# A change to a kernel

A Trainium2 kernel in raw Bass. Each change is traced through the code before it is run; then its result is given, and at the end why.

## The inputs

The reference program's inputs, by name, type and shape:

~~~text
L0_attn_x: float32 [2, 4096, 256]
L0_attn_Wq: float32 [256, 256]
L0_attn_Wk: float32 [256, 256]
L0_attn_Wv: float32 [256, 256]
L0_attn_Walpha: float32 [256, 16]
L0_attn_Wbeta: float32 [256, 16]
L0_attn_A_log: float32 [16]
L0_attn_dt_bias: float32 [16]
L0_attn_Wgate: float32 [256, 256]
L0_attn_Wout: float32 [256, 256]
L0_attn_rms_w: float32 [16]
L0_ffn_gate_w: float32 [32, 256]
L0_ffn_gate_b: float32 [32]
L0_ffn_w1: float32 [32, 257, 1024]
L0_ffn_w2: float32 [32, 1025, 256]
L0_c: float32 [2, 256]
L0_wmod: float32 [256, 1536]
L1_attn_q_w: float32 [256, 256]
L1_attn_q_b: float32 [256]
L1_attn_k_w: float32 [256, 256]
L1_attn_k_b: float32 [256]
L1_attn_v_w: float32 [256, 256]
L1_attn_v_b: float32 [256]
L1_attn_pk_w: float32 [256, 256]
L1_attn_pk_b: float32 [256]
L1_attn_pv_w: float32 [256, 256]
L1_attn_pv_b: float32 [256]
L1_ffn_gate_w: float32 [12, 256]
L1_ffn_expert_bias: float32 [12]
L1_ffn_w1: float32 [8, 512, 256]
L1_ffn_w2: float32 [8, 256, 512]
L1_c: float32 [2, 256]
L1_wmod: float32 [256, 1536]
~~~

## The kernel

This version passes the check below. Parts that the changes do not touch are left out, as marked.

~~~python
import concourse.bass as bass
from concourse import mybir
from concourse.alu_op_type import AluOpType as ALU
from contextlib import ExitStack
F32 = mybir.dt.float32
ACT = mybir.ActivationFunctionType
AX = mybir.AxisListType
AP = bass.AP
BATCH, SEQ, DIM = 2, 4096, 256
TOKENS = BATCH * SEQ
P = 128
HALVES = DIM // P
HEADS, HEAD = 16, 16
CHUNK = 16
# ... lines 15 to 17 left out
MODS = 6 * DIM
MOD_SA, MOD_CA, MOD_GA, MOD_SB, MOD_CB, MOD_GB = range(6)
START = 1
def at(signals):
    return signals + START
# ... lines 23 to 41 left out
class Chain:
    def __init__(self, engine, sem, start=0):
        self.engine, self.sem, self.start, self.steps = engine, sem, start, 0
        self.last = (sem, start)
    def wait(self):
        self.engine.wait_ge(self.last[0], at(self.last[1]))
    def done(self, instruction):
        self.steps += 1
        self.last = (self.sem, self.start + self.steps)
        return instruction.then_inc(self.sem, 1)
    def tell(self, instruction, sem, value):
        self.last = (sem, value)
        return instruction.then_inc(sem, 1)
def spread(ap, size):
    return ap.unsqueeze(len(ap.shape)).broadcast_to(list(ap.shape) + [size])
# ... lines 57 to 62 left out
def build_modulation(nc, d):
    with ExitStack() as ctx:
        sb = lambda name, shape: ctx.enter_context(nc.sbuf_tensor(name, shape, F32))
        sem = Semaphores(nc, ctx, "")
# ... lines 67 to 69 left out
        rows = sb("mod_rows", [BATCH, 2, MODS])
        tmp = sb("mod_tmp", [BATCH, 2, 2, DIM])
        out_ps = ctx.enter_context(nc.psum_tensor("mod_ps", [BATCH, 2, 4 * 512], F32))
# ... lines 73 to 75 left out
        with nc.Block() as block:
            @block.sync
            def _(sync):
# ... lines 79 to 82 left out
                for l in range(2):
                    for b in range(BATCH):
                        for g in range(GROUPS_PER_BATCH):
                            sync.dma_start(d["mod"][l, b * GROUPS_PER_BATCH + g:b * GROUPS_PER_BATCH + g + 1, :],
                                           rows[b:b + 1, l, :]).then_inc(stored, 16)
                all_steps = d["mod_steps"].shape[0]
                for step in range(all_steps):
                    b = step * BATCH // all_steps
                    sync.dma_start(d["mod_steps"][step:step + 1, :], rows[b:b + 1, 1, :]).then_inc(stored, 16)
                sync.wait_ge(stored, at(16 * (2 * GROUPS + all_steps)))
            @block.scalar
            def _(act):
# ... lines 95 to 97 left out
                for l in range(2):
                    ins = act.copy(rows[:, l, :], out_ps[:, l, 0:MODS])
                    ins.then_inc(copied, 1)
# ... lines 101 to 110 left out
            def _(vec):
# ... lines 112 to 117 left out
                for m in (MOD_GA, MOD_GB):
# ... lines 119 to 125 left out
                    ins = vec.tensor_tensor(part[:, :, m, :], tmp[:, 0], tmp[:, 1], ALU.mult)
                    if m == MOD_GB:
                        seq.tell(ins, gated, 1)
                    else:
                        seq.done(ins)
def layernorm_moments(vec, seq, x, stats, moments, scale_shift, tiles, variances_ready, variances_value):
# ... lines 132 to 145 left out
    seq.tell(vec.scalar_tensor_tensor(var, total, 1.0 / DIM, gap, ALU.mult, ALU.add), variances_ready, variances_value)
def layernorm_scale(vec, seq, x, moments, scale_shift, tiles, rooted, rooted_value, out=None):
# ... lines 148 to 151 left out
    for j in range(tiles):
        seq.done(vec.tensor_scalar(out[:, j, :], x[:, j, :], moments[:, 0, j:j + 1], scale_shift[:, 0, j:j + 1],
                                   ALU.subtract, ALU.mult))
def layernorm_steps(vec, seq, x, stats, moments, scale_shift, tiles, rooted, rooted_value, variances_ready, variances_value, out=None):
    layernorm_moments(vec, seq, x, stats, moments, scale_shift, tiles, variances_ready, variances_value)
    layernorm_scale(vec, seq, x, moments, scale_shift, tiles, rooted, rooted_value, out)
PROJ = 4 * DIM + 2 * HEADS
AB = 2 * HEADS
TILE_CHUNKS = P // CHUNK
TILES_OF_GROUP = CHUNK
TILES = TOKENS // P
PAIRS = CHUNK * CHUNK * HEADS
UNITS, WIDTH = 4, 64
QUAD = P // UNITS
def unit_column(u):
    return (u % HALVES) * P + (u // HALVES) * WIDTH
def unit_rows(dram, u, chunk, count):
    return dram[u, :, bass.ds(chunk, count), :].rearrange("t c f -> c t f")
def tile_rows(dram, tile):
    return dram[tile * P:(tile + 1) * P, :]
def build_delta_chunks(nc, d, gamma_last):
    T = CHUNK
    LN = 4
    LAST_A = TILES + 3
    B_AT, C_LAG = TILES_OF_GROUP + 4, TILES_OF_GROUP + 20
    GAMMA_AT = 6
    ITERATIONS = TILES + C_LAG + 1
    PAIR_ROW = 2 * PAIRS // T
    V, K, Q = 0, DIM, 2 * DIM
    with ExitStack() as ctx:
        sb = lambda name, shape: ctx.enter_context(nc.sbuf_tensor("dc_" + name, shape, F32))
        ps = lambda name, shape: ctx.enter_context(nc.psum_tensor("dc_" + name, shape, F32))
        sem = Semaphores(nc, ctx, "dc_")
        both = range(2)
        weights = sb("weights", [P, HALVES, PROJ])
        ident = sb("ident", [P, P])
# ... lines 188 to 194 left out
        scale = sb("scale", [P, 2, LN])
        hT = [sb(f"hT{i}", [P, HALVES, P]) for i in both]
        rows = [sb(f"rows{i}", [P, 4 * DIM]) for i in range(3)]
# ... lines 198 to 212 left out
        Z, AZ, EZ, SQ, W2, ACC, DT, ALPHA, BETA, GAMMA = range(10)
        last = sb("last", [P, HEADS, HEAD])
# ... lines 215 to 217 left out
        blocks = [sb(f"blocks{i}", [P, HEADS, 2, T]) for i in both]
# ... lines 219 to 225 left out
        consts, cleared, rate_ready = map(sem, ("consts", "cleared", "rate_ready"))
        x_in = [sem(f"x_in{i}") for i in both]
        order, order_b, var_ready, rooted, h_ready, turned, hT_ready = map(sem, ("order", "order_b", "var_ready", "rooted", "h_ready", "turned", "hT_ready"))
        vk_done, vk_copied, ab_done, ab_copied, qg_done, rows_ready = map(sem, ("vk_done", "vk_copied", "ab_done", "ab_copied", "qg_done", "rows_ready"))
        squared, small_ready, t2_done, qkT_ready, paired, half_ready, selected = map(sem, (
# ... lines 231 to 234 left out
        b_in, b_small_in, norms_rooted, beta_ready, z_ready, z_abs, z_exp, dt_ready, alpha_ready = map(sem, (
            "b_in", "b_small_in", "norms_rooted", "beta_ready", "z_ready", "z_abs", "z_exp", "dt_ready", "alpha_ready"))
        last_ready, last_turned, last_copied, fac_ready, solved, qkd_ready = map(sem, (
            "last_ready", "last_turned", "last_copied", "fac_ready", "solved", "qkd_ready"))
        fac_out, inverse_out, qkd_out = map(sem.from_zero, ("fac_out", "inverse_out", "qkd_out"))
        c_in = [sem(f"c_in{i}") for i in range(3)]
        blocks_ready, sides_ready, scaled, tile_solved, vw_copied = map(sem, ("blocks_ready", "sides_ready", "scaled", "tile_solved", "vw_copied"))
        out_done = [sem.from_zero(f"out_done{i}") for i in both]
        CONSTS = 16 * (5 + 4 * BATCH)
# ... lines 244 to 247 left out
        with nc.Block() as block:
            @block.sync
            def _(sync):
                def load_x(q):
                    if q >= 2:
                        sync.wait_ge(turned, at((q - 1) * LN))
# ... lines 254 to 267 left out
                def load_tile(c):
# ... lines 269 to 277 left out
                    sync.dma_start(c_rows[i][:, :], tile_rows(d["rows"], c)[:, 0:3 * DIM]).then_inc(c_in[i], 16)
                load_x(0)
                sync.dma_start(weights[:, :, :], d["w_proj"].rearrange("(k p) n -> p k n", p=P)).then_inc(consts, 16)
                sync.dma_start(ident[:, :], d["ident"]).then_inc(consts, 16)
# ... lines 282 to 301 left out
            def _(pool):
                def store_tile(n):
                    pool.wait_ge(rows_ready, at(n + 1))
                    pool.dma_start(tile_rows(d["rows"], n), rows[n % 3][:, :]).then_inc(rows_out[n % 3], 16)
# ... lines 306 to 313 left out
                for n in range(ITERATIONS):
# ... lines 315 to 322 left out
                    if m == TILES_OF_GROUP - 2:
                        pool.wait_ge(solved, at(g + 1))
# ... lines 325 to 337 left out
            def _(pe):
                pe.wait_ge(consts, at(CONSTS))
                def turn(n):
# ... lines 341 to 348 left out
                    mm.then_inc(turned, 1)
# ... lines 350 to 385 left out
                def turn_last(g, solves):
                    pe.wait_ge(last_ready, at(g + 1))
# ... lines 388 to 427 left out
            def _(act):
                act.wait_ge(consts, at(CONSTS))
                act.activation(rate[:, 1, :], rate[:, 0, :], ACT.Exp).then_inc(rate_ready, 1)
                def root(q):
                    act.wait_ge(var_ready, at(q + 1))
                    act.activation(scale[:, 1, :], scale[:, 0, :], ACT.Sqrt).then_inc(rooted, 1)
                def copy_turned(n):
                    act.wait_ge(turned, at(n + 1))
# ... lines 436 to 439 left out
                    for k in range(HALVES):
                        ins = act.activation(hT[n % 2][:, k, :], t1_ps[:, k * P:(k + 1) * P], ACT.Identity, bias=mod_T[:, b, 0, k:k + 1], scale=mod_T[:, b, 1, k:k + 1])
                    ins.then_inc(hT_ready, 1)
                def copy_vk(n):
# ... lines 444 to 448 left out
                    act.copy(rows[n % 3][:, 0:2 * DIM], rows_ps[:, :]).then_inc(vk_copied, 1)
                def copy_ab(n):
# ... lines 451 to 453 left out
                    act.copy(small_row[n % 2][:, 0:AB], t1_ps[:, 2 * P:2 * P + AB]).then_inc(ab_copied, 1)
                def copy_qkT(n):
# ... lines 456 to 459 left out
                    for par in range(2):
                        ins = act.activation(kz[n % 2][:, par, :, :].rearrange("p k t -> p (k t)"), t2_ps[:, 2 * P:4 * P], ACT.Copy, scale=parity[:, par:par + 1])
                    ins.then_inc(qkT_ready, 1)
                def copy_qg(n):
                    act.wait_ge(qg_done, at(n + 1))
                    act.copy(rows[n % 3][:, 2 * DIM:4 * DIM], rows_ps[:, :]).then_inc(rows_ready, 1)
                def square(n):
# ... lines 467 to 469 left out
                    act.activation(squares[n % 2][:, :], rows[n % 3][:, K:K + 2 * DIM], ACT.Square).then_inc(squared, 1)
                def take_first_half(m):
# ... lines 472 to 474 left out
                    act.activation(first_half[:, :].rearrange("p (n t) -> p n t", t=T), pair_ps[:, :, :].rearrange("p r (n c t) -> p (r n) c t", c=2, t=T)[:, :, 0, :],
                                   ACT.Copy, scale=parity[:, 0:1]).then_inc(half_ready, 1)
                def row(n):
                    return steps[:, n, :]
                def make_blocks(c):
# ... lines 480 to 482 left out
                    for par in range(2):
                        ins = act.activation(blocks[c % 2][:, :, par, :], inverse[c % 3][:, :, :], ACT.Copy, scale=parity[:, par:par + 1])
                    ins.then_inc(blocks_ready, 1)
                def copy_vw(c):
# ... lines 487 to 489 left out
                    act.copy(out[c % 2][:, 0:2 * DIM], solve_ps[:, :]).then_inc(vw_copied, 1)
                root(0)
                copy_turned(0)
                for n in range(ITERATIONS):
# ... lines 494 to 513 left out
                    if m == 1:
# ... lines 515 to 517 left out
                        act.activation(row(EZ), row(AZ), ACT.Exp, scale=-1.0).then_inc(z_exp, 1)
                    if m == 3:
                        act.wait_ge(dt_ready, at(g + 1))
                        act.activation(row(ALPHA), row(DT), ACT.Exp, scale=-1.0).then_inc(alpha_ready, 1)
                    if m == GAMMA_AT:
                        act.wait_ge(last_turned, at(g + 1))
                        act.copy(gamma_last[:, :, g * P:(g + 1) * P], solve_ps[:, 0:2 * P].rearrange("p (k c) -> p k c", k=HALVES)).then_inc(last_copied, 1)
# ... lines 525 to 529 left out
            def _(vec):
                vec.memset(decay[:, :], 0.0).then_inc(cleared, 1)
                vec.wait_ge(cleared, at(1))
                vec.memset(view(decay[:, :], [DIM + 1, T], [T, HEADS]), 1.0).then_inc(cleared, 1)
                vec.wait_ge(cleared, at(2))
                vec.wait_ge(consts, at(CONSTS))
# ... lines 536 to 546 left out
                def sum_squares(n):
# ... lines 548 to 550 left out
                    vec.tensor_reduce(small_row[n % 2][:, AB:2 * AB], squares[n % 2][:, :].rearrange("p (h e) -> p h e", e=HEAD), AX.X, ALU.add).then_inc(small_ready, 1)
                def select(m):
# ... lines 553 to 555 left out
                    for r in range(4):
# ... lines 557 to 559 left out
                        ins = vec.scalar_tensor_tensor(to, second, parity[:, 1:2], first, ALU.mult, ALU.add)
                    ins.then_inc(selected, 1)
                def heads(ap):
# ... lines 563 to 573 left out
                def sm(n):
                    return steps[:, n, :].rearrange("p (t h) -> p t h", t=T)
# ... lines 576 to 585 left out
                def invert_norms(g):
# ... lines 587 to 591 left out
                    seq_b.done(vec.tensor_scalar(roots[:, :, HEADS:AB], roots[:, :, HEADS:AB], HEAD ** -0.5, None, ALU.mult))
                def soft_plus(g):
                    vec.wait_ge(z_exp, at(g + 1))
                    seq_b.wait()
                    seq_b.done(vec.tensor_scalar(sm(SQ), sm(EZ), 2.0, None, ALU.add))
                    seq_b.wait()
                    seq_b.done(vec.reciprocal(sm(SQ), sm(SQ)))
                    seq_b.wait()
                    seq_b.done(vec.tensor_tensor(sm(SQ), sm(EZ), sm(SQ), ALU.mult))
                    seq_b.wait()
                    seq_b.done(vec.tensor_tensor(sm(W2), sm(SQ), sm(SQ), ALU.mult))
                    seq_b.wait()
                    seq_b.done(vec.tensor_scalar(sm(ACC), sm(W2), 1.0 / 15.0, None, ALU.mult))
                    for n in (13, 11, 9, 7, 5, 3):
                        seq_b.wait()
                        seq_b.done(vec.scalar_tensor_tensor(sm(ACC), sm(ACC), 1.0 / n, sm(W2), ALU.add, ALU.mult))
                    seq_b.wait()
                    seq_b.done(vec.scalar_tensor_tensor(sm(ACC), sm(ACC), 1.0, sm(SQ), ALU.add, ALU.mult))
                    seq_b.wait()
                    seq_b.done(vec.tensor_scalar(sm(Z), sm(Z), 0.0, None, ALU.max))
                    seq_b.wait()
                    seq_b.done(vec.scalar_tensor_tensor(sm(DT), sm(ACC), 2.0, sm(Z), ALU.mult, ALU.add))
                    seq_b.wait()
                    seq_b.tell(vec.tensor_tensor(sm(DT), sm(DT), rate[:, 1:2, :].broadcast_to([P, T, HEADS]), ALU.mult), dt_ready, g + 1)
                def decays(g):
                    vec.wait_ge(alpha_ready, at(g + 1))
                    if g > 0:
                        seq_b.wait()
                        seq_b.done(vec.memset(view(decay[:, :], [DIM + 1, T], [T, HEADS]), 1.0))
                    for lag in range(1, T):
                        seq_b.wait()
                        seq_b.done(vec.tensor_tensor(lag_v(decay, lag), view(decay[:, :], [DIM + 1, T - lag], [T, HEADS], offset=lag - 1),
                                                     sm(ALPHA)[:, lag:T, :], ALU.mult))
                    seq_b.wait()
                    seq_b.done(vec.tensor_tensor(sm(GAMMA), view(decay[:, :], [1, T], [T, HEADS]),
                                                 sm(ALPHA)[:, 0:1, :].broadcast_to([P, T, HEADS]), ALU.mult))
                    seq_b.wait()
                    if g > 0:
                        vec.wait_ge(last_turned, at(g))
                    seq_b.tell(vec.tensor_copy(last[:, :, :], spread(sm(GAMMA)[:, T - 1, :], HEAD)), last_ready, g + 1)
                def factors(g):
                    r_k, r_q = roots[:, :, 0:HEADS], roots[:, :, HEADS:AB]
                    f = [fac[:, :, n * HEADS:(n + 1) * HEADS] for n in range(4)]
                    vec.wait_ge(beta_ready, at(g + 1))
                    if g > 0:
                        vec.wait_ge(fac_out, 16 * g)
                    seq_b.wait()
                    seq_b.done(vec.tensor_tensor(rows_of_pairs(decay), rows_of_pairs(decay), spread(r_k, T), ALU.mult))
                    seq_b.done(vec.tensor_tensor(sm(SQ), sm(BETA), r_k, ALU.mult))
                    seq_b.done(vec.tensor_copy(f[0], sm(BETA)))
                    seq_b.done(vec.scalar_tensor_tensor(f[3], sm(GAMMA), -1.0, r_q, ALU.mult, ALU.mult))
                    seq_b.done(vec.tensor_copy(turned_view(1), r_q))
                    seq_b.wait()
                    seq_b.done(vec.tensor_scalar(turned_view(0), sm(SQ), -1.0, None, ALU.mult))
                    seq_b.done(vec.tensor_tensor(f[1], sm(SQ), sm(GAMMA), ALU.mult))
# ... lines 647 to 657 left out
                def eliminate(g, r):
# ... lines 659 to 665 left out
                    ins = vec.tensor_tensor(rest, rest, product, ALU.add)
                    if r == T - 2:
                        seq_b.tell(ins, solved, g + 1)
                    else:
                        seq_b.done(ins)
                def weigh_queries(g, step):
# ... lines 672 to 674 left out
                    else:
                        seq_b.wait()
                        seq_b.tell(vec.tensor_tensor(rows_of_pairs(qkd), rows_of_pairs(qkd), over_rows(1), ALU.mult), qkd_ready, g + 1)
# ... lines 678 to 701 left out
                        select((n - 4) // 2)
                    if 0 <= n - 1 < TILES:
                        sum_squares(n - 1)
                    if n % LN == 2 and n // LN + 1 < TILES // LN:
                        normalize(n // LN + 1)
                    c = n - C_LAG
                    if 0 <= c < TILES:
                        scale_tile(c)
                    g, m = group_at(n)
                    if m is not None:
                        work_on_group(g, m)
                vec.wait_ge(scaled, at(TILES))
# ... lines 714 to 733 stand in the diff
        consts, cleared = map(sem, ("consts", "cleared"))
# ... lines 735 to 741 stand in the diff
        state_ready = [sem(f"state_ready{b}") for b in range(BATCH)]
        primed = sem("primed")
        decay_ready = [sem(f"decay_ready{b}") for b in range(BATCH)]
        vw_v = d["vw"].rearrange("(b i p) f -> b i p f", b=BATCH, p=P)
        vw_c = d["vw"].rearrange("(b i c t) f -> b i t c f", b=BATCH, c=N, t=CHUNK)
        PAIR = BATCH_TILES // 2
        WQ_LOADS = 2 * BATCH * 16
        LOADS = 2 * UNITS * BATCH * 16
# ... lines 750 to 767 stand in the diff
                        sync.dma_start(wq_rows[i][:, b, 1, :], vw_v[b, bass.ds(tile, 1), :, 3 * DIM:4 * DIM].rearrange("a p f -> (a p) f")).then_inc(wq_in[i], 16)
                def load(tile, i):
                    for b in range(BATCH):
                        for u in range(UNITS):
                            sync.dma_start(k_rows[i][rows_of(u), b, :, :],
                                           vw_c[b, bass.ds(tile, 1), :, :, 2 * DIM + unit_column(u):2 * DIM + unit_column(u) + WIDTH].rearrange("a t c f -> (a t) c f")).then_inc(rows_in[i], 16)
                            sync.dma_start(u_rows[i][rows_of(u), b, :, :],
                                           vw_c[b, bass.ds(tile, 1), :, :, unit_column(u):unit_column(u) + WIDTH].rearrange("a t c f -> (a t) c f")).then_inc(rows_in[i], 16)
                def store(tile, i):
                    for b in range(BATCH):
                        sync.dma_start(uqs_v[:, bass.ds(tile * N + b * (CHUNKS // BATCH), N), :], solved[i][:, b, :, :]).then_inc(out_done[i], 16)
                def tile_pair(ii, left):
                    for i in both:
                        tile = ii * 2 + i
                        for b in range(BATCH):
                            sync.wait_ge(state_written[b], at((tile + 1) * N))
                        if left > 3 + i:
                            load_wq(tile + 3, 1 - i)
                        if left > 2 + i:
                            load(tile + 2, i)
                        store(tile, i)
                for i in both:
                    load_wq(i, i)
                    load(i, i)
                sync.wait_ge(turned, at(SETS))
                load_wq(2, 0)
                with sync.Fori(0, PAIR - 2) as ii:
                    tile_pair(ii, 6)
                tile_pair(PAIR - 2, 4)
                tile_pair(PAIR - 1, 2)
                for i in both:
# ... lines 799 to 842 stand in the diff
                        turn(0, 0, 0, n, k)
                with pe.Fori(0, PAIR - 1) as ii:
                    tile_pair(ii, more=True)
                tile_pair(PAIR - 1, more=False)
            @block.scalar
# ... lines 848 to 855 stand in the diff
                        act.wait_ge(gammas_ready, at((tile + 1) * BATCH))
                        for c in range(N):
# ... lines 858 to 868 stand in the diff
                with act.Fori(0, PAIR - 1) as ii:
                    tile_pair(ii, more=True)
                tile_pair(PAIR - 1, more=False)
            @block.vector
# ... lines 873 to 890 stand in the diff
                        vec.wait_ge(rows_in[i], at((ii + 1) * LOADS))
                        vec.wait_ge(out_done[i], at(ii * STORES))
                        for c in range(N):
                            for b in range(BATCH):
                                vec.wait_ge(state_read[b], at(tile * N + c + 1))
                                vec.tensor_tensor(solved[i][:, b, c, :], u_rows[i][:, b, c, :], read_ps[b][:, 0:WIDTH], ALU.subtract).then_inc(u_ready[b], 1)
                            if c == TAKE_AT and (more or i == 0):
# ... lines 898 to 905 stand in the diff
                for n in range(SETS):
                    copy_turned(0, 0, n)
                with vec.Fori(0, PAIR - 1) as ii:
                    tile_pair(ii, more=True)
                tile_pair(PAIR - 1, more=False)
BATCH_TILES = SEQ // P
def flat(tile):
    return tile.rearrange("p t f -> p (t f)")
def build_delta_outputs(nc, d):
    T = CHUNK
    LATE = T // 2
    VEC_STEPS = 13
    FIRST_LOADS = 16 * (1 + 2 * UNITS)
    with ExitStack() as ctx:
        sb = lambda name, shape: ctx.enter_context(nc.sbuf_tensor("do_" + name, shape, F32))
        ps = lambda name, shape: ctx.enter_context(nc.psum_tensor("do_" + name, shape, F32))
        sem = Semaphores(nc, ctx, "do_")
        ident = sb("ident", [P, P])
        w_out = sb("w_out", [P, HALVES, DIM])
        rms_w = sb("rms_w", [P, HEAD])
        both = range(2)
# ... lines 927 to 939 left out
        consts, order, gate_silu, gate_scaled, rms_ready, rms_rooted, o_ready = map(sem, (
            "consts", "order", "gate_silu", "gate_scaled", "rms_ready", "rms_rooted", "o_ready"))
        turned, oT_ready, projected, y_used, x_ready = map(sem, ("turned", "oT_ready", "projected", "y_used", "x_ready"))
# ... lines 943 to 945 left out
        with nc.Block() as block:
            @block.sync
            def _(sync):
                sync.dma_start(ident[:, :], d["ident"]).then_inc(consts, 16)
                sync.dma_start(w_out[:, :, :], d["w_out"].rearrange("(k p) n -> p k n", p=P)).then_inc(consts, 16)
                sync.dma_start(rms_w[:, :], d["rms_w"].partition_broadcast(P)).then_inc(consts, 16)
                def load(g):
                    i = g % 2
                    sync.dma_start(qkd[i][:, :], chunk_rows(d["qkd"], g)).then_inc(first_in[i], 16)
                    for a, tile in enumerate((u, o)):
                        for n in range(UNITS):
                            sync.dma_start(tile[i][:, :, unit_column(n):unit_column(n) + WIDTH], unit_rows(d["uqs"][:, a], n, g * P, P)).then_inc(first_in[i], 16)
                    sync.dma_start(gate[i][:, :, :], d["rows"].rearrange("(g p t) f -> g p t f", g=GROUPS, p=P)[g, :, :, 3 * DIM:4 * DIM]).then_inc(rows_in[i], 16)
# ... lines 959 to 972 left out
            def _(act):
                with act.Fori(0, GROUPS // 2) as r:
                    for parity in both:
# ... lines 976 to 980 left out
                        for j in range(T):
                            act.wait_ge(turned, at(g * T + j + 1))
                            act.wait_ge(projected, at(g * T + j - 1 if j >= 2 else g * T))
                            act.copy(flat(oT[j % 2][:, :, :]), tr_ps[j % 2][:, 0:2 * P]).then_inc(oT_ready, 1)
            @block.gpsimd
            def _(pool):
                pool.wait_ge(consts, at(48))
                with pool.Fori(0, GROUPS // 2) as r:
                    for parity in both:
                        g = r * 2 + parity
                        pool.wait_ge(gate_silu, at(g + 1))
                        rows = gate[parity][:, :, :].rearrange("p t (h e) -> p (t h) e", e=HEAD)
                        pool.tensor_tensor(rows, rows, rms_w[:, :].unsqueeze(1).broadcast_to([P, T * HEADS, HEAD]), ALU.mult).then_inc(gate_scaled, 1)
            @block.tensor
            def _(pe):
                pe.wait_ge(consts, at(48))
                with pe.Fori(0, GROUPS // 2) as r:
                    for parity in both:
# ... lines 999 to 1010 left out
                        for j in range(T + 1):
                            if j < T:
# ... lines 1013 to 1015 left out
                                mm.then_inc(turned, 1)
# ... lines 1017 to 1067 left out
EXPERTS, TOP, HIDDEN = 32, 8, 1024
HC = HIDDEN // P
def build_token_choice(nc, d, merged, chosen):
    T = CHUNK
# ... lines 1072 to 1075 left out
    with ExitStack() as ctx:
        sb = lambda name, shape: ctx.enter_context(nc.sbuf_tensor("tc_" + name, shape, F32))
        ps = lambda name, shape: ctx.enter_context(nc.psum_tensor("tc_" + name, shape, F32))
        sem = Semaphores(nc, ctx, "tc_")
        both = range(2)
        ident = sb("ident", [P, P])
# ... lines 1082 to 1106 left out
        consts, order, shifted, weights_ready, var_ready, rooted, h_ready, turned, hT_ready = map(sem, (
            "consts", "order", "shifted", "weights_ready", "var_ready", "rooted", "h_ready", "turned", "hT_ready"))
        routed, logits_out, peak_ready, exp_done, chosen_ready, chosen_turned, chosen_copied, part_done, part_ready, summed, merged_out = map(sem, (
            "routed", "logits_out", "peak_ready", "exp_done", "chosen_ready", "chosen_turned", "chosen_copied", "part_done", "part_ready", "summed", "merged_out"))
        x_in = [sem(f"x_in{i}") for i in both]
        CONSTS = 16 * (4 + BATCH + 4 * BATCH)
        sem.start()
        with nc.Block() as block:
            @block.sync
            def _(sync):
# ... lines 1117 to 1121 left out
                sync.dma_start(ident[:, :], d["ident"]).then_inc(consts, 16)
# ... lines 1123 to 1134 left out
            def _(pe):
                pe.wait_ge(consts, at(CONSTS))
# ... lines 1137 to 1140 left out
                def turn(q, half):
# ... lines 1142 to 1148 left out
                    mm.then_inc(turned, 1)
# ... lines 1150 to 1192 left out
            def _(act):
                act.wait_ge(consts, at(CONSTS))
# ... lines 1195 to 1197 left out
                def copy_turned(q):
                    for half in range(2):
                        n = q * 2 + half
                        act.wait_ge(turned, at(n + 1))
                        if q >= 2:
                            act.wait_ge(routed, at(q - 1))
                        act.copy(hT[q % 2][:, :, half * 2 * P:(half + 1) * 2 * P], tr_ps[n % 2][:, :].rearrange("p (k t) -> p k t", k=HALVES)).then_inc(hT_ready, 1)
# ... lines 1205 to 1225 left out
                for n in range(GROUPS):
# ... lines 1227 to 1230 left out
                    act.copy(chosen_T[:, i * T:(i + 1) * T, :].rearrange("p t e -> p (t e)"), ch_ps[n % 2][:, :]).then_inc(chosen_copied, 1)
            @block.vector
            def _(vec):
                vec.wait_ge(consts, at(CONSTS))
# ... lines 1235 to 1242 left out
                def normalize(g):
# ... lines 1244 to 1249 left out
                    for j in range(T):
                        ins = vec.tensor_scalar(h[:, g, j, :], x[g % 2][:, j, :], moments[:, 0, j:j + 1], ss[:, 0, j:j + 1], ALU.subtract, ALU.mult)
# ... lines 1252 to 1292 left out
def build_experts(nc, d, merged, expert_out):
# ... lines 1294 to 1297 left out
    with ExitStack() as ctx:
        sb = lambda name, shape: ctx.enter_context(nc.sbuf_tensor("ex_" + name, shape, F32))
        ps = lambda name, shape: ctx.enter_context(nc.psum_tensor("ex_" + name, shape, F32))
        sem = Semaphores(nc, ctx, "ex_")
        both = range(2)
# ... lines 1303 to 1308 left out
        rows = sb("rows", [P, HIDDEN])
# ... lines 1310 to 1315 left out
        consts, cleared, picked_ready, up_done, rows_ready, rows_turned, h_ready, gelu_ready, down_done, outs_ready, outs_turned, finished = map(sem, (
# ... lines 1317 to 1410 left out
    T = CHUNK
    with ExitStack() as ctx:
        sb = lambda name, shape: ctx.enter_context(nc.sbuf_tensor("sc_" + name, shape, F32))
        ps = lambda name, shape: ctx.enter_context(nc.psum_tensor("sc_" + name, shape, F32))
        sem = Semaphores(nc, ctx, "sc_")
# ... lines 1416 to 1478 left out
STEP = NT * P
STEPS = SEQ // STEP
ALL_STEPS = BATCH * STEPS
# ... lines 1482 to 1488 left out
ZERO_TILES = 4
# ... lines 1490 to 1505 left out
def build_window_attention(nc, d, logits):
# ... lines 1507 to 1510 left out
    with ExitStack() as ctx:
        sb = lambda name, shape, dt=F32: ctx.enter_context(nc.sbuf_tensor("wa_" + name, shape, dt))
        ps = lambda name, shape: ctx.enter_context(nc.psum_tensor("wa_" + name, shape, F32))
        sem = Semaphores(nc, ctx, "wa_")
        ident = sb("ident", [P, P])
# ... lines 1516 to 1524 left out
        both = range(2)
# ... lines 1526 to 1561 left out
        consts, cleared, order, var_ready, rooted, h_ready = map(sem, ("consts", "cleared", "order", "var_ready", "rooted", "h_ready"))
        h_in, x_in, x_out = ([sem(f"{n}{i}") for i in both] for n in ("h_in", "x_in", "x_out"))
        turned, hT_ready, wide_done, wide_out, carried, v_done, v_used, o_done, o_used = map(sem, (
# ... lines 1565 to 1568 left out
        CONSTS = 16 * 15
# ... lines 1570 to 1573 left out
        with nc.Block() as block:
            @block.sync
            def _(sync):
                for tile, name in ((ident, "ident"), (ones, "ones"), (means, "means"), (nears, "nears"), (col_bias, "col_bias"),
                                   (band, "band"), (keep, "keep")):
# ... lines 1579 to 1617 left out
            def _(pe):
                pe.wait_ge(consts, at(CONSTS))
                pe.wait_ge(cleared, at(CLEARED))
                def turn(it, i):
# ... lines 1622 to 1719 left out
            def _(act):
# ... lines 1721 to 1740 left out
                def copy_wide(it, i, n):
                    act.wait_ge(wide_done, at(it * WIDE + n + 1))
                    m = n % 2
                    if n < 2:
                        ins = act.copy(phT[:, m, 1:1 + STEP], wide_ps[m][:, :])
                    else:
                        which = (n - 2) // 2
                        to = (qT[i][:, m, :], kT[i][:, m, WINDOW:WINDOW + STEP], pT[i][:, m, :])[which]
                        ins = act.activation(to, wide_ps[m][:, :], ACT.Identity, bias=col_bias[:, which, m:m + 1])
# ... lines 1750 to 1778 left out
                for n in range(SLOT_TILES // ZERO_TILES):
                    rows = d["xs"][n * ZERO_TILES * P:(n + 1) * ZERO_TILES * P, :]
# ... lines 1781 to 1807 left out
            def _(vec):
# ... lines 1809 to 1922 left out
                last = ALL_STEPS - 1
# ... lines 1924 to 1934 left out
        sb = lambda name, shape, dt=F32: ctx.enter_context(nc.sbuf_tensor("sl_" + name, shape, dt))
        ps = lambda name, shape: ctx.enter_context(nc.psum_tensor("sl_" + name, shape, F32))
        sem = Semaphores(nc, ctx, "sl_")
        before = sb("before", [P, P])
# ... lines 1939 to 1962 left out
        consts, order, either_ready, counted, gap_ready, gap_exp, found = map(sem, (
            "consts", "order", "either_ready", "counted", "gap_ready", "gap_exp", "found"))
# ... lines 1965 to 2071 left out
        sb = lambda name, shape, dt=F32: ctx.enter_context(nc.sbuf_tensor("dp_" + name, shape, dt))
        sem = Semaphores(nc, ctx, "dp_")
# ... lines 2074 to 2117 left out
def build_slot_experts(nc, d, route):
    tile_expert = route["tile_expert"]
    AHEAD = 2
    with ExitStack() as ctx:
        sb = lambda name, shape, dt=F32: ctx.enter_context(nc.sbuf_tensor("se_" + name, shape, dt))
        ps = lambda name, shape: ctx.enter_context(nc.psum_tensor("se_" + name, shape, F32))
        sem = Semaphores(nc, ctx, "se_")
        both = range(2)
        ident = sb("ident", [P, P])
# ... lines 2127 to 2135 left out
        consts = sem("consts")
# ... lines 2137 to 2253 left out
def build_combine(nc, d, route):
    slots, shares, pass_w = route["slots"], route["shares"], route["pass_w"]
    VEC_STEPS, PREPARE_STEPS = 30, 2
    with ExitStack() as ctx:
        sb = lambda name, shape, dt=F32: ctx.enter_context(nc.sbuf_tensor("cb_" + name, shape, dt))
        sem = Semaphores(nc, ctx, "cb_")
        both = range(2)
# ... lines 2261 to 2266 left out
        cleared, order, to_ready, passed = map(sem, ("cleared", "order", "to_ready", "passed"))
# ... lines 2268 to 2339 left out
        sb = lambda name, shape, dt=F32: ctx.enter_context(nc.sbuf_tensor("mx_" + name, shape, dt))
# ... lines 2341 to 2365 left out
def constants():
# ... lines 2367 to 2375 left out
    tables = {
        "ident": np.eye(P),
        "block_mask": np.tile(np.kron(np.eye(WIDTH // HEAD), np.ones((HEAD, HEAD))), (P // WIDTH, 1)),
# ... lines 2379 to 2437 left out
~~~

## The check

Each version is built for the chip and then run in the instruction-level simulator with its race detector on. The run must end, and the outputs must be finite and agree with the reference within bounds. A version can fail by a data race, a semaphore race, a deadlock, NaN or inf, wrong values, a read of memory that it has not written, or a refusal by the build. The simulator fills memory that was never written with NaN and refuses most reads of bytes that still belong to an earlier tile.

## Change 1, to the kernel above

~~~diff
--- before.py
+++ after.py
@@ -714,20 +714,22 @@
 BATCH_TILES = SEQ // P
 def build_state_scan(nc, d, gamma_last):
     N = TILE_CHUNKS
+    BLOCK = 2 * HEAD
+    SIDES = WIDTH // BLOCK
     with ExitStack() as ctx:
         sb = lambda name, shape: ctx.enter_context(nc.sbuf_tensor("ss_" + name, shape, F32))
         ps = lambda name, shape: ctx.enter_context(nc.psum_tensor("ss_" + name, shape, F32))
         sem = Semaphores(nc, ctx, "ss_")
         both = range(2)
         ident = sb("ident", [P, P])
-        block_mask = sb("block_mask", [P, WIDTH])
+        block_mask = sb("block_mask", [P, BLOCK])
         wq_rows = [sb(f"wq_rows{i}", [P, BATCH, 2, DIM]) for i in both]
         k_rows = [sb(f"k_rows{i}", [P, BATCH, N, WIDTH]) for i in both]
         u_rows = [sb(f"u_rows{i}", [P, BATCH, N, WIDTH]) for i in both]
         solved = [sb(f"solved{i}", [P, BATCH, N, WIDTH]) for i in both]
-        wq = [sb(f"wq{i}", [P, BATCH, UNITS, N, 2 * CHUNK]) for i in both]
+        wq = [sb(f"wq{i}", [P, BATCH, HALVES, N, 2 * CHUNK]) for i in both]
         gammas = [sb(f"gammas{i}", [P, BATCH, HALVES, N]) for i in both]
-        state = [sb(f"state{b}", [P, HALVES, WIDTH]) for b in range(BATCH)]
+        state = [sb(f"state{b}", [P, HALVES, BLOCK]) for b in range(BATCH)]
         turn_ps = [ps(f"turn_ps{i}", [P, HALVES, 2 * P]) for i in both]
         read_ps = [ps(f"read_ps{b}", [P, 512]) for b in range(BATCH)]
         write_ps = [ps(f"write_ps{b}", [P, HALVES, 512]) for b in range(BATCH)]
@@ -735,7 +737,7 @@
         rows_in = [sem(f"rows_in{i}") for i in both]
         wq_in = [sem(f"wq_in{i}") for i in both]
         out_done = [sem(f"out_done{i}") for i in both]
-        turned, wq_low, wq_high, gammas_ready = map(sem, ("turned", "wq_low", "wq_high", "gammas_ready"))
+        turned, wq_first, wq_second, gammas_ready = map(sem, ("turned", "wq_first", "wq_second", "gammas_ready"))
         state_read = [sem(f"state_read{b}") for b in range(BATCH)]
         u_ready = [sem(f"u_ready{b}") for b in range(BATCH)]
         state_written = [sem(f"state_written{b}") for b in range(BATCH)]
@@ -750,18 +752,27 @@
         STORES = BATCH * 16
         uqs_v = d["uqs"].rearrange("u a t c f -> (u a t) c f")
         SETS = BATCH * 2
+        CONSTS = (1 + P // BLOCK) * 16
         TURN_AT, COPY_AT, TAKE_AT = 1, 2, 7
         def rows_of(u):
             return slice(u * QUAD, u * QUAD + CHUNK)
-        def side_of(u):
-            return slice(u // HALVES * WIDTH, (u // HALVES + 1) * WIDTH)
+        def state_of(u, s):
+            g = u // HALVES * SIDES + s
+            return slice(g * BLOCK, (g + 1) * BLOCK)
+        def columns_of(s):
+            return slice(s * BLOCK, (s + 1) * BLOCK)
+        def blocks():
+            for turn in range(SIDES):
+                for u in range(UNITS):
+                    yield u, (u + turn) % SIDES, u % HALVES
         sem.start()
         with nc.Block() as block:
             @block.sync
             def _(sync):
                 sync.dma_start(ident[:, :], d["ident"]).then_inc(consts, 16)
-                sync.dma_start(block_mask[:, :], d["block_mask"]).then_inc(consts, 16)
-                sync.wait_ge(cleared, at(4))
+                for g in range(P // BLOCK):
+                    sync.dma_start(block_mask[g * BLOCK:(g + 1) * BLOCK, :], d["block_mask"][g * BLOCK:(g + 1) * BLOCK, columns_of(g % SIDES)]).then_inc(consts, 16)
+                sync.wait_ge(cleared, at(2))
                 def load_wq(tile, i):
                     for b in range(BATCH):
                         sync.dma_start(wq_rows[i][:, b, 0, :], vw_v[b, bass.ds(tile, 1), :, DIM:2 * DIM].rearrange("a p f -> (a p) f")).then_inc(wq_in[i], 16)
@@ -799,44 +810,45 @@
                     sync.wait_ge(out_done[i], at(PAIR * STORES))
             @block.tensor
             def _(pe):
-                pe.wait_ge(consts, at(32))
+                pe.wait_ge(consts, at(CONSTS))
                 def turn(tile, i, pair, n, k):
                     if n == 0 and k == 0:
                         pe.wait_ge(wq_in[i], at((pair + 1) * WQ_LOADS))
                     if n >= 2 and k == 0:
-                        pe.wait_ge(wq_low, at(tile * SETS + n - 1))
-                        pe.wait_ge(wq_high, at(tile * SETS + n - 1))
+                        pe.wait_ge(wq_first, at(tile * SETS + n - 1))
+                        pe.wait_ge(wq_second, at(tile * SETS + n - 1))
                     mm = pe.transpose(turn_ps[n % 2][:, k, 0:P], wq_rows[i][:, n // 2, n % 2, k * P:(k + 1) * P], ident[:, :])
                     if k == HALVES - 1:
                         mm.then_inc(turned, 1)
                 def tile_pair(ii, more):
                     for i in both:
                         tile = ii * 2 + i
-                        pe.wait_ge(wq_low, at((tile + 1) * SETS))
-                        pe.wait_ge(wq_high, at((tile + 1) * SETS))
+                        pe.wait_ge(wq_first, at((tile + 1) * SETS))
+                        pe.wait_ge(wq_second, at((tile + 1) * SETS))
                         for c in range(N):
+                            now = pe.snap(at(tile * N + c + 1))
                             turning = TURN_AT <= c < TURN_AT + SETS and (more or i == 0)
                             for b in range(BATCH):
-                                pe.wait_ge(state_ready[b], at(tile * N + c + 1))
-                                for u in range(UNITS):
-                                    k = u % HALVES
-                                    mm = pe.matmul(read_ps[b][u * QUAD:(u + 1) * QUAD, 0:WIDTH], wq[i][:, b, u, c, :], state[b][:, k, :], start=True, stop=True, skip_group_check=True)
+                                pe.wait_ge(consts, at(CONSTS))
+                                pe.wait_ge(state_ready[b], now)
+                                for u, s, k in blocks():
+                                    mm = pe.matmul(read_ps[b][u * QUAD:(u + 1) * QUAD, columns_of(s)], wq[i][state_of(u, s), b, k, c, :], state[b][state_of(u, s), k, :], start=True, stop=True, skip_group_check=True)
                                 mm.then_inc(state_read[b], 1)
                             if turning:
                                 turn(tile + 1, 1 - i, ii + i, c - TURN_AT, 0)
                             for b in range(BATCH):
-                                pe.wait_ge(decay_ready[b], at(tile * N + c + 1))
-                                pe.wait_ge(u_ready[b], at(tile * N + c + 1))
-                                for u in range(UNITS):
-                                    k = u % HALVES
-                                    mm = pe.matmul(write_ps[b][side_of(u), k, 0:WIDTH], k_rows[i][rows_of(u), b, c, :], solved[i][rows_of(u), b, c, :], start=False, stop=True, skip_group_check=True)
+                                pe.wait_ge(consts, at(CONSTS))
+                                pe.wait_ge(decay_ready[b], now)
+                                pe.wait_ge(u_ready[b], now)
+                                for u, s, k in blocks():
+                                    mm = pe.matmul(write_ps[b][state_of(u, s), k, 0:BLOCK], k_rows[i][rows_of(u), b, c, columns_of(s)], solved[i][rows_of(u), b, c, columns_of(s)], start=False, stop=True, skip_group_check=True)
                                 mm.then_inc(state_written[b], 1)
                             if turning:
                                 turn(tile + 1, 1 - i, ii + i, c - TURN_AT, 1)
                 for b in range(BATCH):
                     pe.wait_ge(state_ready[b], at(1))
                     for k in range(HALVES):
-                        mm = pe.matmul(write_ps[b][:, k, 0:WIDTH], ident[:, :], state[b][:, k, :], start=True, stop=True, skip_group_check=True)
+                        mm = pe.matmul(write_ps[b][:, k, 0:BLOCK], ident[:, :], state[b][:, k, :], start=True, stop=True, skip_group_check=True)
                 mm.then_inc(primed, 1)
                 for n in range(SETS):
                     for k in range(HALVES):
@@ -848,8 +860,8 @@
             def _(act):
                 def copy_turned(tile, i, n):
                     act.wait_ge(turned, at(tile * SETS + n + 1))
-                    act.copy(wq[i][side_of(0), n // 2, 0:HALVES, :, n % 2 * CHUNK:(n % 2 + 1) * CHUNK],
-                             turn_ps[n % 2][side_of(0), :, 0:P].rearrange("p k (c t) -> p k c t", c=N)).then_inc(wq_low, 1)
+                    act.copy(wq[i][:, n // 2, 0, :, n % 2 * CHUNK:(n % 2 + 1) * CHUNK],
+                             turn_ps[n % 2][:, 0, 0:P].rearrange("p (c t) -> p c t", c=N)).then_inc(wq_first, 1)
                 def tile_pair(ii, more):
                     for i in both:
                         tile = ii * 2 + i
@@ -858,11 +870,10 @@
                             for b in range(BATCH):
                                 act.wait_ge(state_ready[b], at(tile * N + c + 1))
                                 for k in range(HALVES):
-                                    ins = act.activation(write_ps[b][:, k, 0:WIDTH], state[b][:, k, :], ACT.Copy, scale=gammas[i][:, b, k, c:c + 1])
+                                    ins = act.activation(write_ps[b][:, k, 0:BLOCK], state[b][:, k, :], ACT.Copy, scale=gammas[i][:, b, k, c:c + 1])
                                 ins.then_inc(decay_ready[b], 1)
                             if COPY_AT <= c < COPY_AT + SETS and (more or i == 0):
                                 copy_turned(tile + 1, 1 - i, c - COPY_AT)
-                act.wait_ge(cleared, at(4))
                 for n in range(SETS):
                     copy_turned(0, 0, n)
                 act.wait_ge(primed, at(1))
@@ -873,18 +884,17 @@
             def _(vec):
                 for i in both:
                     vec.memset(u_rows[i][:, :, :, :], 0.0).then_inc(cleared, 1)
-                    vec.memset(wq[i][:, :, :, :, :], 0.0).then_inc(cleared, 1)
                 for b in range(BATCH):
                     vec.memset(state[b][:, :, :], 0.0).then_inc(state_ready[b], 1)
-                vec.wait_ge(consts, at(32))
+                vec.wait_ge(consts, at(CONSTS))
                 def take_gammas(tile, i, used):
                     for b in range(BATCH):
                         vec.wait_ge(decay_ready[b], at(used * N))
                         vec.tensor_copy(gammas[i][:, b, :, :], gamma_last[:, :, bass.ds(tile * N + b * (CHUNKS // BATCH), N)]).then_inc(gammas_ready, 1)
                 def copy_turned(tile, i, n):
                     vec.wait_ge(turned, at(tile * SETS + n + 1))
-                    vec.tensor_copy(wq[i][side_of(HALVES), n // 2, HALVES:UNITS, :, n % 2 * CHUNK:(n % 2 + 1) * CHUNK],
-                                    turn_ps[n % 2][side_of(HALVES), :, 0:P].rearrange("p k (c t) -> p k c t", c=N)).then_inc(wq_high, 1)
+                    vec.tensor_copy(wq[i][:, n // 2, 1, :, n % 2 * CHUNK:(n % 2 + 1) * CHUNK],
+                                    turn_ps[n % 2][:, 1, 0:P].rearrange("p (c t) -> p c t", c=N)).then_inc(wq_second, 1)
                 def tile_pair(ii, more):
                     for i in both:
                         tile = ii * 2 + i
@@ -898,8 +908,8 @@
                                 take_gammas(tile + 1, 1 - i, tile)
                             for b in range(BATCH):
                                 vec.wait_ge(state_written[b], at(tile * N + c + 1))
-                                vec.tensor_tensor(state[b][:, :, :], write_ps[b][:, :, 0:WIDTH],
-                                                  block_mask[:, :].unsqueeze(1).broadcast_to([P, HALVES, WIDTH]), ALU.mult).then_inc(state_ready[b], 1)
+                                vec.tensor_tensor(state[b][:, :, :], write_ps[b][:, :, 0:BLOCK],
+                                                  block_mask[:, :].unsqueeze(1).broadcast_to([P, HALVES, BLOCK]), ALU.mult).then_inc(state_ready[b], 1)
                             if COPY_AT <= c < COPY_AT + SETS and (more or i == 0):
                                 copy_turned(tile + 1, 1 - i, c - COPY_AT)
                 take_gammas(0, 0, 0)
~~~

### Trace

1. Hunks in diff order.
   - Sizes: `BLOCK` = 32, `SIDES` = 2. `block_mask` becomes [128, 32], `wq` [128, 2, 2, 8, 32], `state` [128, 2, 32].
   - Semaphores: `wq_low`/`wq_high` become `wq_first`/`wq_second`; `CONSTS` = (1 + 4) * 16 = 80.
   - Helpers: `state_of`, `columns_of` and `blocks()` replace `side_of`.
   - Sync: four mask loads replace one; `cleared` target goes from 4 to 2.
   - Tensor: 8 small matmuls per read and per write, `now = pe.snap(...)`, extra `consts` waits, narrower priming.
   - Scalar: `copy_turned` takes half 0 on all partitions; its `cleared` wait goes.
   - Vector: `wq` memsets go; `copy_turned` takes half 1; state update is 32 wide.

2. Mask. Table `block_mask` is four 16x16 ones blocks on a 64x64 diagonal, repeated twice. Group g=0 takes rows 0-31, columns 0-31; g=1 rows 32-63, columns 32-63; g=2 and g=3 repeat that. Each is two complete heads, the same diagonal part that the old mask kept. With `ident`, five DMAs give 80, and `at(80)` = 81 after the start signal. Waiting for the entire total leaves no partial count to satisfy it.

3. Are the state blocks the same mathematics? `blocks()` yields (u,s,k) = (0,0,0), (1,1,1), (2,0,0), (3,1,1), (0,1,0), (1,0,1), (2,1,0), (3,0,1). Their `state_of` groups are 0,1,2,3,1,0,3,2.
   - Read: K = 32 rows of `wq[i][state_of(u, s), b, k, c, :]`, M = 32, against [32, 32] state, into rows u*32 and columns s*32. Both operands start at the same partition (0/32/64/96), and output starts on a quadrant. All 64 columns of every quadrant are written by the two s, so the subtraction reads no unset word.
   - The old zeros in `wq` hid the other side of a 128-row contraction; now only the owning rows enter it.
   - Write: K = 16 at `rows_of(u)`, M = N = 32, into group g and bank k. Heads in a different 32-block were masked to zero before, so leaving them out changes nothing.

4. Accumulation bits. Priming still has `start=True` on all 128 partitions, columns 0:32 of bank k. The later writes are `start=False` in those same columns, so they add to the decayed state which ScalarE wrote. No subsequent matmul with start targets `write_ps`. The read group uses start twice per bank and quadrant (s=0, s=1), but the second clears bits, not data, and neither accumulates. Values hold.

5. Do two row tiles meet in one bank and quadrant? In the write, each (group, bank) pair occurs exactly once: (0,0), (1,1), (2,0), (3,1), (1,0), (0,1), (3,0), (2,1). In the read, quadrant 0 of `read_ps[b]` is written by row tile 0 first and row tile 1 fifth. The Trainium skill, on PSUM, says different row tiles writing one bank and quadrant concurrently can collide. Three other matmuls lie between, but matmuls on different tiles overlap with starts a few ns apart, so spacing is no proof of separation. The Trainium skill on TensorE does say matmuls finish in program order. Columns are disjoint, so no byte is contested. This remains a hardware risk.

6. Removed memsets of `wq`: does each byte have a writer before its first read? Set n writes batch n // 2 and columns (n % 2)*16 of 32. Sets 0..3 cover both batches and both column halves. ScalarE fills half index 0, VectorE index 1, over 128 partitions and 8 chunks. PE waits for both at `(tile + 1) * SETS` = 4 for tile 0. Coverage is complete.

7. Removed waits. `act.wait_ge(cleared, at(4))` ordered ScalarE's copy behind the `wq` memsets, which are gone. Sync still needs the two `u_rows` memsets, exactly two increments, so `at(2)` is the full count. `u_rows` rows outside `rows_of` remain zero for the 128-partition subtract.

8. WAR on `wq`. At tile 0, chunks 1-4 turn tile 1 into `wq[1]`; at tile 1 the same refills `wq[0]`. The transpose carrying `turned` follows tile 0's reads in PE program order, and its completion is awaited by both copies. The last tile has `more` false and i=1, so nothing is turned.

9. PSUM access of the copies. `turn_ps[i]` is [128, 2, 256] fp32: 2048 bytes, so both halves occupy one bank. Previously ScalarE read partitions 0-63 and VectorE 64-127. Now `turn_ps[n % 2][:, 0, 0:P]` and `turn_ps[n % 2][:, 1, 0:P]` touch the same four quadrants. Both wait only for `turned` n+1, and nothing orders them. The Trainium skill on PSUM says ScalarE and VectorE reading one bank and quadrant together collide on the chip, even at disjoint columns. As a memory race in the ordinary sense it is absent: both are reads, and the next transpose there waits for `wq_first` and `wq_second` at n-1, which covers both readers. Whether the check counts two reads as a bank conflict is not settled by the printed lines.

10. PE waits. `now` at tile 0, c=0 is `at(1)` = 2; at tile 31, c=7 it is `at(256)` = 257. These equal the replaced expressions. In the closing `tile_pair(PAIR - 1, ...)` the argument is a plain integer; no printed line shows how `snap` treats it. The added `consts` waits are already met at 81 and cannot block. `state_ready`, `decay_ready` and `u_ready` still get one increment per chunk, so the cycle read, subtract, write, update stays closed.

11. Operands. `write_ps[b][:, :, 0:BLOCK]` and the broadcast mask are [128, 2, 32]; only one tensor input is in PSUM. Copies rearrange [128, 128] into [128, 8, 16] on both sides. SBUF shrinks. Nothing illegal appears.

12. Weighing. Arithmetic, coverage, counts and write ordering hold. The riskiest new access is the pair of unordered reads of one `turn_ps` bank, followed by the two row tiles in `read_ps`. The line that closes the byte hazard for the former is the pair of waits on `wq_first` and `wq_second` before reuse; the collision rule itself stays open. A pass is narrowly expected, with a reported PSUM bank conflict as the main alternative.

Verdict before the run: it passes the check (chance of passing: 57 in 100).

### Result

The version failed with a data race.

~~~text
PsumBankConflict: PSUM bank conflict (core 0): Activation READ(ss_turn_ps0) and the earlier DVE READ(ss_turn_ps0) both use PSUM bank 0, partitions 0-31, and nothing orders them: the earlier instruction is DVE instruction #906 and engine Activation is only synchronized with DVE instructions through #903.
Prior Instruction I-17384 : DVE TensorCopy wait:S[ss_turned]>=2 out=[dt.float32@ss_wq0_set+256:[[1024, 128], [32, 8], [1, 16]]] in=[dt.float32@ss_turn_ps0_set+256:[[512, 128], [1, 128]]]  update:S[ss_wq_second]++1
Current Instruction I-17067 : ACT TensorCopy wait:S[ss_turned]>=2 out=[dt.float32@ss_wq0_set:[[1024, 128], [32, 8], [1, 16]]] in=[dt.float32@ss_turn_ps0_set:[[512, 128], [1, 128]]]  update:S[ss_wq_first]++1
~~~

## Trying a fix

Step 9 found this fault: DVE #906 and the ACT copy, both released by ss_turned>=2, read the two halves of ss_turn_ps0 in bank 0, partitions 0-31. With all eight banks allocated, splitting the copies at partition 64 separates their quadrants without extra space.

~~~diff
--- before.py
+++ after.py
@@ -861,6 +861,6 @@
                 def copy_turned(tile, i, n):
                     act.wait_ge(turned, at(tile * SETS + n + 1))
-                    act.copy(wq[i][:, n // 2, 0, :, n % 2 * CHUNK:(n % 2 + 1) * CHUNK],
-                             turn_ps[n % 2][:, 0, 0:P].rearrange("p (c t) -> p c t", c=N)).then_inc(wq_first, 1)
+                    act.copy(wq[i][0:WIDTH, n // 2, 0:HALVES, :, n % 2 * CHUNK:(n % 2 + 1) * CHUNK],
+                             turn_ps[n % 2][0:WIDTH, :, 0:P].rearrange("p k (c t) -> p k c t", c=N)).then_inc(wq_first, 1)
                 def tile_pair(ii, more):
                     for i in both:
@@ -894,6 +894,6 @@
                 def copy_turned(tile, i, n):
                     vec.wait_ge(turned, at(tile * SETS + n + 1))
-                    vec.tensor_copy(wq[i][:, n // 2, 1, :, n % 2 * CHUNK:(n % 2 + 1) * CHUNK],
-                                    turn_ps[n % 2][:, 1, 0:P].rearrange("p (c t) -> p c t", c=N)).then_inc(wq_second, 1)
+                    vec.tensor_copy(wq[i][WIDTH:P, n // 2, 0:HALVES, :, n % 2 * CHUNK:(n % 2 + 1) * CHUNK],
+                                    turn_ps[n % 2][WIDTH:P, :, 0:P].rearrange("p k (c t) -> p k c t", c=N)).then_inc(wq_second, 1)
                 def tile_pair(ii, more):
                     for i in both:
~~~

ScalarE now reads quadrants 0 and 1, VectorE quadrants 2 and 3, so the unordered copies never share a bank and quadrant. Together they still fill both halves of `wq` on all 128 partitions, with unchanged increments and waits. The run stopped at the first set, so the row tiles in `read_ps`, which step 5 left open, may yet be reported; the copy shapes match the passing version, which makes a pass likely. Chance of passing: 80 in 100.

The patched version failed with a data race.

~~~text
PsumBankConflict: PSUM bank conflict (core 0): PE WRITE(ss_read_ps0) and the earlier PE WRITE(ss_read_ps0) both use PSUM bank 2, partitions 0-31, and nothing orders them: the earlier instruction is PE instruction #8993 and engine PE is only synchronized with PE instructions through #8992. PSUM collision: two Tensor Engine matmuls from different row tiles (stationary operands at SBUF partitions 0 and 32, tiling mode 32x32) write the same PSUM bank quadrant (partitions 0-31 and 0-31) without ordering. The PE array runs different row tiles of one tiling mode concurrently; on trn2 this is NRT error 1004 (PSUM_COLLISION) at 4 or more fp32 columns per matmul and silently wrong sums at 1-2 columns. Order the two with a semaphore wait, or put them on different banks. (neuron-cc's scheduler fences such pairs, in a pass concourse does not run; Tile serializes the accesses to each PSUM bank.)
[cut]
~~~

### A second try, on top of the first

The run shows that the first fault is gone; one that it hid now appears, the pair left open in step 5. Both numbers in the visible part belong to PE: the earlier write is #8993, and PE is synchronized with itself only through #8992. `blocks()` yields (0,0,0) first and (0,1,0) fifth. Both write partitions 0-31 of `ss_read_ps0`, bank 2, with stationary rows from `state_of` starting at 0 and 32. Quadrants 1 to 3 repeat the pattern, as does `read_ps[1]`. The eight-matmul read in change 1 set it off; disjoint columns do not help. No PSUM bank is free, so completion of the first four must be awaited before the fifth. In the write each group and bank occurs once, so it needs no such wait.

~~~diff
--- before.py
+++ after.py
@@ -744,4 +744,5 @@
         state_ready = [sem(f"state_ready{b}") for b in range(BATCH)]
         primed = sem("primed")
+        side_read = [sem(f"side_read{b}") for b in range(BATCH)]
         decay_ready = [sem(f"decay_ready{b}") for b in range(BATCH)]
         vw_v = d["vw"].rearrange("(b i p) f -> b i p f", b=BATCH, p=P)
@@ -832,5 +833,8 @@
                                 pe.wait_ge(consts, at(CONSTS))
                                 pe.wait_ge(state_ready[b], now)
-                                for u, s, k in blocks():
+                                for n, (u, s, k) in enumerate(blocks()):
+                                    if n == UNITS:
+                                        mm.then_inc(side_read[b], 1)
+                                        pe.wait_ge(side_read[b], now)
                                     mm = pe.matmul(read_ps[b][u * QUAD:(u + 1) * QUAD, columns_of(s)], wq[i][state_of(u, s), b, k, c, :], state[b][state_of(u, s), k, :], start=True, stop=True, skip_group_check=True)
                                 mm.then_inc(state_read[b], 1)
~~~

The fourth matmul signals `side_read[b]` once per chunk, and the fifth waits for exactly that count, `now`. Matmuls finish in program order, so the first four are then complete. The next chunk's read is already ordered through `state_read`, the subtraction and `state_ready`. Two more semaphores are needed; their start signal likely comes from the left-out `Semaphores` class. The remaining risk is a later fault that these two hid. Chance of passing: 83 in 100.

The patched version passed the check.

The pass confirms both repairs together: the copies split by quadrant, and the second half of `blocks()` waits for the first. No chip ran it. The patch cures both faults and gives up overlap between the two halves of each read. The second try's "must be awaited" is too strong: one side per bank, shared by the batches under other waits, would also separate the row tiles. The start signal of `side_read` rested on the left-out `Semaphores` class.

## Why change 1 failed

The Trainium skill's page on PSUM decides both faults. Two engines may not be in one bank and 32-partition quadrant together, two reads included; different quadrants of one bank ran clean. `side_of(0)` and `side_of(HALVES)` kept the copies on partitions 0-63 and 64-127.

The same page bars unordered writes from different row tiles of one tiling mode to one bank and quadrant. The old read contracted over all 128 rows, so it had no separate row tiles.

On a chip, overlapping ScalarE and VectorE reads raised `PSUM_COLLISION`, and colliding readers mostly got wrong data. Row-tile writes raised the error at four or more fp32 columns per matmul; here there are 32.

The trace in hindsight. Step 9 reached the exact pair and the rule, then left it open: "Whether the check counts two reads as a bank conflict is not settled by the printed lines." The run settled it: two reads count. With no wait between the copies, that was a fault, not a residual risk. Step 12 also left the collision rule open and still narrowly expected a pass; the waits that it names order PE's next transpose behind the readers, not the two readers against each other. Its claim that "write ordering" holds is false as well: nothing in change 1 orders the row tiles' writes to `read_ps`.

Step 5 was too mild in the same way. "Columns are disjoint, so no byte is contested" does not answer a bank rule, and finishing in program order does not keep two matmuls from overlapping. The first try's run reported that pair once the first fault was gone.

To carry over. When a change alters which engine reaches which part of PSUM, or cuts a matmul into row tiles, check that the accesses keep to different banks or different 32-partition quadrants, or that a wait orders them; in one bank and quadrant, two unordered accesses by two engines, reads included, or two unordered writes from different row tiles of one tiling mode, count as a conflict even at disjoint columns.
